# A change to a kernel

A Trainium2 kernel in raw Bass. Each change is traced through the code before it is run; then its result is given, and at the end why.

## The inputs

From the reference program:

~~~python
kernel_name = 'mk_perceiver_d1_seqx_r4_761e1c'
~~~

The reference program's inputs, by name, type and shape:

~~~text
x: float32 [2, 256, 256]
ctx_1024: float32 [2, 4096, 256]
L0_xattn_w_q: float32 [256, 256]
L0_xattn_w_kv: float32 [256, 32]
L0_xattn_w_concat: float32 [256, 256]
L0_attn_W_qkv: float32 [256, 3072]
L0_attn_b_qkv: float32 [3072]
L0_attn_W_out: float32 [1024, 256]
L0_attn_b_out: float32 [256]
L0_ffn_gate_w: float32 [16, 256]
L0_ffn_gate_bias: float32 [16]
L0_ffn_Wg: float32 [16, 128, 256]
L0_ffn_Wu: float32 [16, 128, 256]
L0_ffn_Wd: float32 [16, 256, 128]
L0_ffn_Ws_g: float32 [256, 256]
L0_ffn_Ws_u: float32 [256, 256]
L0_ffn_Ws_d: float32 [256, 256]
~~~

## The kernel

This version passes the check below. Parts that the changes do not touch are left out, as marked.

~~~python
from contextlib import ExitStack
import numpy as np
import concourse.bass as bass
from concourse import mybir
ALU = mybir.AluOpType
ACT = mybir.ActivationFunctionType
AX = mybir.AxisListType.X
F32 = mybir.dt.float32
BF16 = mybir.dt.bfloat16
I32 = mybir.dt.int32
F32R = mybir.dt.float32r
P = 128
B, L, D = 2, 256, 256
S = 4096
T = B * L // P
KD = D // P
XH, XD = 16, 16
KT = S // P
CW = 512
NCH = XH * L // CW
NBLK = CW // P
QUADS = KT // 4
VW = 32
AH, AD = 16, 64
DIM = AH * AD
NPAIR = AH // 2
AQ = KD * 2 * P
VG = 512
NCYC = NPAIR * B
E, I = 16, 128
NE = 2 + E
EU = KD * 2 * P
NG, TG, TOPK = 4, 2, 4
RU, RD, RG, RH = 4, 3, 3, 3
# ... lines 35 to 37 left out
FOR_EXP, FOR_MAX = slice(0, 64), slice(64, 128)
LEAD = NBLK + 1
SUMS_AT = 12
NPAIR_K = S // 1024
PRO = [("xT", 0), ("kv", 0, 0), ("qT", 0, 0), ("ks", 0, 0), ("ks", 0, 1), ("qs", 0), ("max", 0, 0, 0), ("max", 0, 1, 0),
# ... lines 43 to 47 left out
       ("qs", 5), ("rows", 0)]
LATER = [("kv", 1, 0), ("qs", 6), ("v", 1, 0), ("ks", 1, 0), ("ks", 1, 1), ("ks", 1, 2), ("ks", 1, 3), ("kv", 1, 1),
         ("qs", 7), ("ks", 1, 4), ("ks", 1, 5), ("ks", 1, 6), ("ks", 1, 7), ("v", 1, 1)]
NCHUNK = B * NCH
def placed():
# ... lines 53 to 55 left out
    for c in range(8, NCHUNK):
        at.setdefault((c - 2, 14), []).append(("qs", c))
    for g in range(1, NCHUNK):
        at.setdefault((g - 1, 30), []).append(("rows", g))
# ... lines 60 to 63 left out
AHEAD_OF = [(c, blk, kp) for c in range(1, NCHUNK) for blk in range(NBLK) for kp in range(NPAIR_K)][NPAIR_K:]
def pair_at(g, s):
    n = (g * KT + s) // 2
    return AHEAD_OF[n] if n < len(AHEAD_OF) else None
def turns():
    exp_turn, max_turn = {}, {}
    for what in PRO:
        ring = max_turn if what[0] == "max" else exp_turn
# ... lines 72 to 82 stand in the diff
EXP_TURN, MAX_TURN = turns()
CYCLES = [(p, b) for p in range(NPAIR - 2) for b in range(B)] + [(p, b) for b in range(B) for p in (NPAIR - 2, NPAIR - 1)]
CYCLE_OF = {pb: n for n, pb in enumerate(CYCLES)}
LAST_OF = [max(n for n, (p, b) in enumerate(CYCLES) if b == batch) for batch in range(B)]
def fills():
    at = {1: [("q", 1), ("v", 0, 2), ("k", 1), ("v", 0, 3)]}
# ... lines 89 to 100 left out
class Chain:
    def __init__(self, eng, sem):
        self.eng, self.sem, self.n, self.extra = eng, sem, 0, 0
# ... lines 104 to 109 left out
    def step(self, ins):
        self.n += 1
        ins.then_inc(self.sem, 1)
        self.eng.wait_ge(self.sem, self.extra + self.n)
def build(nc, x, ctxT, w_q, w_kv, w_cat, w_qk, w_v, b_qkv, w_out, b_out, gate_wT, gate_b, w_up, w_down, out):
    with ExitStack() as stack:
        def sb(name, shape, dt=F32):
            return stack.enter_context(nc.sbuf_tensor(name, shape, dt))
        def sem(name):
            return stack.enter_context(nc.semaphore(name))
        bank = [stack.enter_context(nc.psum_tensor(f"bank{i}", [P, 512], F32)) for i in range(4)]
        pairS = [stack.enter_context(nc.psum_tensor(f"pairS{i}", [P, 1024], F32)) for i in range(2)]
        ACC = bank[2]
# ... lines 123 to 129 stand in the diff
        xn = sb("xn", [P, T, D])
        xnT = sb("xnT", [P, KD, B * L])
        st6 = sb("st6", [P, T, 6])
        mv = sb("mv", [P, T, 2])
        rv = sb("rv", [P, T])
        ry = sb("ry", [P, T])
        rt = sb("rt", [P, T])
        wcat = sb("wcat", [P, KD, D])
        Pb = sb("Pb", [P, 4, 1024])
        O = sb("O", [P, T, D])
        wA = [sb(f"wA{i}", [P, AQ]) for i in range(2)]
        wO = [sb(f"wO{i}", [P, D]) for i in range(2)]
# ... lines 142 to 144 left out
        bqkv = sb("bqkv", [P, 3, NPAIR])
        bq8 = sb("bq8", [P, NPAIR])
        bo2 = sb("bo2", [1, 2, D])
        one_row = sb("one_row", [1, P])
        gwT = sb("gwT", [P, KD, E])
        gb = sb("gb", [P, E])
        cw = sb("cw", [P, T, NE])
        PT = Pb[:].rearrange("p a (c k) -> p (a c) k", k=512)
# ... lines 153 to 157 left out
        with ExitStack() as cross:
            def xb(name, shape, dt=F32):
                return cross.enter_context(nc.sbuf_tensor(name, shape, dt))
            identr = xb("identr", [P, P], F32R)
            ctx = [xb(f"ctx{i}", [P, KD, S // 2]) for i in range(2)]
            wq = xb("wq", [P, KD, D])
            wkv = xb("wkv", [P, KD, 2 * XD])
            kvh, kvl = xb("kvh", [P, 2, 512], F32R), xb("kvl", [P, 2, 512], F32R)
            qh, ql = xb("qh", [P, KD, B * L], F32R), xb("ql", [P, KD, B * L], F32R)
# ... lines 167 to 169 left out
            osum = xb("osum", [P, NBLK, XD + 1])
            kparts = [xb(f"kparts{b}", [P, S], F32R) for b in range(B)]
            qparts = xb("qparts", [P, B * XH * L], F32R)
            V = [xb(f"V{b}", [P, KT, VW]) for b in range(B)]
# ... lines 174 to 178 left out
        kTb = [sb(f"kTb{i}", [P, B * L]) for i in range(2)]
        wV = [sb(f"wV{i}", [P, KD * VG]) for i in range(2)]
        wVh, wVl = ([sb(f"{name}{i}", [P, KD * VG], F32R) for i in range(2)] for name in ("wVh", "wVl"))
        xh, xl = sb("xh", [P, KD, B * L], F32R), sb("xl", [P, KD, B * L], F32R)
        wAh, wAl = ([sb(f"{name}{i}", [P, AQ], F32R) for i in range(2)] for name in ("wAh", "wAl"))
        qb = [sb(f"qb{i}", [P, B * L]) for i in range(2)]
        vn = [sb(f"vn{i}", [P, T, VG]) for i in range(2)]
        wU = [sb(f"wU{i}", [P, EU]) for i in range(RU)]
        wD = [sb(f"wD{i}", [P, D]) for i in range(RD)]
        wUh, wUl = ([sb(f"{name}{i}", [P, EU], F32R) for i in range(RU)] for name in ("wUh", "wUl"))
        wDh, wDl = ([sb(f"{name}{i}", [P, D], F32R) for i in range(RD)] for name in ("wDh", "wDl"))
        hh, hl = ([sb(f"{name}{i}", [P, 512], F32R) for i in range(RH)] for name in ("hh", "hl"))
        x_in, wq_in, wkv_in = sem("x_in"), sem("wq_in"), sem("wkv_in")
        late_in = sem("late_in")
        ctx_in = [[sem(f"ctx_in{b}{s}") for s in range(2)] for b in range(B)]
# ... lines 194 to 199 stand in the diff
        wU_in = [sem(f"wU_in{i}") for i in range(RU)]
        wD_in = [sem(f"wD_in{i}") for i in range(RD)]
        out_done = sem("out_done")
        v_init, bq_done = sem("v_init"), sem("bq_done")
        ident_done, const_done = sem("ident_done"), sem("const_done")
        dve_chain, pool_chain = sem("dve_chain"), sem("pool_chain")
        ln_done, xnT_ps = sem("ln_done"), sem("xnT_ps")
        mparts_ready = sem("mparts_ready")
        pv_done = sem("pv_done")
        acc_saved, accT_ps = sem("acc_saved"), sem("accT_ps")
        o_done, oT_ps, oT_done, y_ps = sem("o_done"), sem("oT_ps"), sem("oT_done"), sem("y_ps")
        q_ps, k_ps, v_ps = sem("q_ps"), sem("k_ps"), sem("v_ps")
        q_moved, k_moved, v_moved = sem("q_moved"), sem("k_moved"), sem("v_moved")
        s_ps, s_max, s_exp, s_rcp, s_norm = sem("s_ps"), sem("s_max"), sem("s_exp"), sem("s_rcp"), sem("s_norm")
        pT_ps, pT_done, av_ps, aT_done, ao_ps = sem("pT_ps"), sem("pT_done"), sem("av_ps"), sem("aT_done"), sem("ao_ps")
        wO_used = sem("wO_used")
        gate_ps, cw_done, gate_exp = sem("gate_ps"), sem("cw_done"), sem("gate_exp")
        xh_done, xl_done = sem("xh_done"), sem("xl_done")
        wA_hi, wA_lo, wV_hi, wV_lo = sem("wA_hi"), sem("wA_lo"), sem("wV_hi"), sem("wV_lo")
        wU_hi, wU_lo, wD_hi, wD_lo, hT_hi, hT_lo = (sem(n) for n in ("wU_hi", "wU_lo", "wD_hi", "wD_lo",
                                                                     "hT_hi", "hT_lo"))
        up_ps, sil_done, hT_done, down_ps, down_read = (sem("up_ps"), sem("sil_done"), sem("hT_done"),
                                                        sem("down_ps"), sem("down_read"))
# ... lines 223 to 226 left out
        def _(sp):
# ... lines 228 to 236 left out
            for s in range(2):
                sp.wait_ge(exp_filled, EXP_TURN["kv", 0, s] + 1)
# ... lines 239 to 247 left out
            sp.dma_start(bqkv[:], b_qkv).then_inc(late_in, 16)
# ... lines 249 to 252 left out
            sp.wait_ge(exp_filled, EXP_TURN["kv", 1, 1] + 1)
# ... lines 254 to 287 left out
        def _(pool):
            ch = Chain(pool, pool_chain)
            TT, CP = nc.gpsimd.tensor_tensor, nc.gpsimd.tensor_copy
# ... lines 291 to 302 left out
            CP(identr[:], ident[:]).then_inc(pick_done, 1)
# ... lines 304 to 308 left out
            for c in range(NCHUNK):
# ... lines 310 to 312 left out
                if c >= 2:
                    pool.wait_ge(exp_filled, EXP_TURN["rows", c - 2] + 1)
# ... lines 315 to 361 left out
        def _(pe):
            mm, tr = nc.tensor.matmul, nc.tensor.transpose
            def batch_T(src, b, dst):
                for k in range(KD):
                    for t in range(2):
                        last = tr(dst[:, k * L + t * P:k * L + (t + 1) * P],
                                  src[:, 2 * b + t, k * P:(k + 1) * P], ident[:])
                return last
            def norm_batch_T(n, b, dst):
                pe.wait_ge(ln_done, n)
                batch_T(xn, b, dst).then_inc(xnT_ps, 1)
            known = [0, 0]
            def have(what):
                if EXP_TURN[what] + 1 > known[0]:
                    known[0] = EXP_TURN[what] + 1
                    pe.wait_ge(exp_free, known[0])
                if what in HALVED and HALVED.index(what) + 1 > known[1]:
                    known[1] = HALVED.index(what) + 1
                    pe.wait_ge(low_done, known[1])
            def exp_bank(what):
                n = EXP_TURN[what]
                if n >= 3:
                    have(AT_TURN[n - 3])
                return EXP[n % 3]
            def max_bank(what):
                n = MAX_TURN[what]
                if n >= 2:
                    pe.wait_ge(max_free, n - 1)
                return pairS[n % 2]
            def x_T(b):
                dst = exp_bank(("xT", b))
                pe.wait_ge(ln_done, b + 1)
                batch_T(xn, b, dst).then_inc(exp_filled, 1)
            def q_T(m, b):
                dst = exp_bank(("qT", m, b))
                if m == 0:
                    have(("xT", b))
                    if b == 0:
                        pe.wait_ge(wq_in, 16)
                for k in range(KD):
                    last = mm(dst[:, 0:L], wq[:, k, m * P:(m + 1) * P], xnT[:, k, b * L:(b + 1) * L],
                              start=(k == 0), stop=(k == KD - 1))
                last.then_inc(exp_filled, 1)
            def kv_proj(b, s):
                dst = exp_bank(("kv", b, s))
# ... lines 407 to 409 left out
                for k in range(KD):
                    for j in range(4):
                        last = mm(dst[32 * j:32 * j + 32, :], wkv[:, k, :],
                                  ctx[s][:, k, j * 512:(j + 1) * 512],
                                  start=(k == 0), stop=(k == KD - 1))
                last.then_inc(exp_filled, 1)
            def k_rows(b, t):
                dst, n, j = exp_bank(("ks", b, t)), 2 * b + t // 4, t % 4
                have(("kv", b, t // 4))
                if b + t == 0:
                    pe.wait_ge(pick_done, 1)
                mm(dst[:], pickK[0][:, j, :], kvh[:, n % 2, :], start=True, stop=False)
                mm(dst[:], pickK[1][:, j, :], kvl[:, n % 2, :], start=False, stop=True).then_inc(exp_filled, 1)
            def v_rows_of(b, s):
                dst, n = exp_bank(("v", b, s)), 2 * b + s
                have(("kv", b, s))
                for t in range(4):
                    cols = slice(t * P, (t + 1) * P)
                    mm(dst[:, cols], kvh[:, n % 2, cols], identr[:], start=True, stop=False)
                    last = mm(dst[:, cols], kvl[:, n % 2, cols], identr[:], start=False, stop=True)
                last.then_inc(exp_filled, 1)
            def q_rows(c):
                dst, b = exp_bank(("qs", c)), c // NCH
                for i in range(2):
                    h = 2 * (c % NCH) + i
                    have(("qT", h // 8, b))
                    src = slice(b * L, (b + 1) * L)
                    mm(dst[:, i * L:(i + 1) * L], pickQ[0][:, h % 8, :], qh[:, h // 8, src], start=True, stop=False)
                    last = mm(dst[:, i * L:(i + 1) * L], pickQ[1][:, h % 8, :], ql[:, h // 8, src],
                              start=False, stop=True)
                last.then_inc(exp_filled, 1)
            def max_rows(c):
                dst = exp_bank(("rows", c))
                pe.wait_ge(mparts_ready, c + 1)
                for i in range(NBLK):
                    last = mm(dst[0:98, i * P:(i + 1) * P], mparts[c % 2][:, i, :], identr[:], start=True, stop=True)
                last.then_inc(exp_filled, 1)
            turn_of = {"xT": x_T, "qT": q_T, "kv": kv_proj, "ks": k_rows, "v": v_rows_of, "qs": q_rows,
                       "rows": max_rows}
            def max_ready(c, blk, kp):
                for i in range(2):
                    have(("ks", c // NCH, 2 * kp + i))
                have(("qs", c))
                return max_bank(("max", c, blk, kp))
            def max_half(c, blk, kp, i, dst, rows):
                at, k = c * CW + blk * P, (2 * kp + i) * 512
                last = mm(dst[:, i * 512:(i + 1) * 512], qparts[rows, at:at + P],
# ... lines 457 to 467 stand in the diff
                cols = slice(side * L, (side + 1) * L)
                for j in range(4):
                    t = 4 * v + j
                    last = mm(ACC[32 * j:32 * j + 32, cols], V[g // NCH][:, t, :], PT[:, t % 8, cols],
                              start=(v == 0 and side == 0), stop=(v == QUADS - 1 and side == 1))
                if side:
                    last.then_inc(pv_done, 1)
            def sums(g, dst):
                pe.wait_ge(acc_saved, g + 1)
                for i in range(NBLK):
                    last = tr(dst[:, i * P:(i + 1) * P], accS[:, i * P:(i + 1) * P], ident[:])
# ... lines 479 to 488 stand in the diff
                pe.wait_ge(oT_done, b + 1)
# ... lines 490 to 496 stand in the diff
            for what in PRO:
                if what[0] == "max":
                    dst = max_ready(*what[1:])
                    for i in range(2):
                        max_half(*what[1:], i, dst, (FOR_EXP, FOR_MAX)[i])
                else:
                    turn_of[what[0]](*what[1:])
            pe.wait_ge(const_done, 1)
# ... lines 505 to 518 stand in the diff
                        have(("rows", g))
# ... lines 520 to 533 stand in the diff
                        if s >= 4:
                            weighted(g, s // 4 - 1, side)
                        elif g:
                            weighted(g - 1, QUADS - 1, side)
            G = NCHUNK
            PJ, SB, PTB, AOB, OUTB = [half[0], half[1]], [half[2], half[3]], XB[0], XB[1], [ACC, MISC]
            def project(dst, terms):
                for k in range(KD):
                    for n, (left, right) in enumerate(terms(k)):
                        last = mm(dst, left, right, start=(k == 0 and n == 0), stop=(k == KD - 1 and n == 2))
                return last
            def rows_of(p, which, dst, cols, done):
                def terms(k):
                    c = slice((k * 2 + which) * P, (k * 2 + which + 1) * P)
                    return ((wAh[p % 2][:, c], xh[:, k, cols]), (wAh[p % 2][:, c], xl[:, k, cols]),
                            (wAl[p % 2][:, c], xh[:, k, cols]))
                pe.wait_ge(wA_lo, p + 1)
                project(dst, terms).then_inc(done, 1)
            def values(what, dst):
                g, t = what[1:]
                tok = slice(t * P, (t + 1) * P)
                def terms(k):
                    c = slice(k * VG, (k + 1) * VG)
                    return ((xh[:, k, tok], wVh[g][:, c]), (xl[:, k, tok], wVh[g][:, c]), (xh[:, k, tok], wVl[g][:, c]))
                pe.wait_ge(wV_lo, g + 1)
                project(dst, terms).then_inc(v_ps, 1)
            def bank_moved(what):
                if what[0] == "v":
                    pe.wait_ge(v_moved, V_ORDER.index(what) + 1)
                else:
                    pe.wait_ge(q_moved if what[0] == "q" else k_moved, what[1] + 2)
            def fill(what):
# ... lines 566 to 568 left out
                if what[0] == "v":
                    values(what, PJ[n % 2])
                elif what[0] == "q":
                    rows_of(what[1], 0, PJ[n % 2], slice(0, B * L), q_ps)
                else:
                    rows_of(what[1], 1, PJ[n % 2], slice(0, B * L), k_ps)
            def attn_scores(n):
                p, b = CYCLES[n]
                moved = n + 1 if p == 0 else p + 2
                pe.wait_ge(q_moved, moved)
                pe.wait_ge(k_moved, moved)
                if n:
                    pe.wait_ge(s_exp, 2 * n)
                for hf in range(2):
                    q0 = b * L + hf * P
                    for h in range(2):
                        r = slice(64 * h, 64 * h + 64)
                        last = mm(SB[h][:, hf * L:(hf + 1) * L], qb[p % 2][r, q0:q0 + P],
                                  kTb[p % 2][r, b * L:(b + 1) * L], start=True, stop=True)
                        if hf:
                            last.then_inc(s_ps, 1)
            def attn_T(u):
                pe.wait_ge(s_norm, u + 1)
                if u:
                    pe.wait_ge(pT_done, u)
                for kt in range(2):
                    for hf in range(2):
                        last = tr(PTB[:, kt * L + hf * P:kt * L + (hf + 1) * P],
                                  sp_[:, u % 4, hf * L + kt * P:hf * L + (kt + 1) * P], ident[:])
                last.then_inc(pT_ps, 1)
            def attn_out(n):
                p, b = CYCLES[n]
                pe.wait_ge(pT_done, 2 * n + 2)
                pe.wait_ge(v_moved, V_ORDER.index(("v", p // 4, 2 * b + 1)) + 1)
                if p:
                    pe.wait_ge(aT_done, CYCLE_OF[p - 1, b] + 1)
                for kt in range(2):
                    for h in range(2):
                        r = slice(64 * h, 64 * h + 64)
                        c = (p % 4) * P + 64 * h
                        last = mm(AOB[r, b * L:(b + 1) * L], vn[p // 4][:, 2 * b + kt, c:c + 64],
                                  spT[:, h, kt * L:(kt + 1) * L], start=(kt == 0), stop=(kt == 1))
                last.then_inc(av_ps, 1)
            def out_product(n):
                p, b = CYCLES[n]
                pe.wait_ge(aT_done, n + 1)
                pe.wait_ge(wO_in[p % 2], 16 * (p // 2 + 1))
                for t in (2 * b, 2 * b + 1):
                    last = mm(OUTB[b][:, (t % 2) * D:(t % 2 + 1) * D], aT[p % 2][:, t * P:(t + 1) * P],
                              wO[p % 2][:], start=False, stop=False, skip_group_check=True)
                last.then_inc(wO_used, 1)
            def begin_out(o):
# ... lines 621 to 646 stand in the diff
            rows_of(0, 0, PJ[0][:, second], second, q_ps)
            rows_of(0, 1, PJ[1][:, second], second, k_ps)
            attn_scores(1)
            for what in FILLS[1]:
                fill(what)
            attn_out(0)
            for n in range(2, NCYC):
                attn_scores(n)
                attn_T(2 * n - 2)
# ... lines 656 to 658 left out
                attn_T(2 * n - 1)
# ... lines 660 to 664 left out
            attn_T(2 * n - 2)
            out_product(n - 2)
            attn_T(2 * n - 1)
            attn_out(n - 1)
            out_product(n - 1)
            GU, DB = [(half[0], half[1]), (half[2], half[3]), (bank[0], bank[1])], [ACC, MISC]
            def gate(b):
                for t in (2 * b, 2 * b + 1):
                    for k in range(KD):
                        for n, xt in enumerate((xh, xl)):
                            last = mm(ACC[:, t * E:(t + 1) * E], xt[:, k, t * P:(t + 1) * P].bitcast(F32), gwT[:, k, :],
                                      start=(k == 0 and n == 0), stop=(k == KD - 1 and n == 1))
                return last
            def up(e, cols=slice(0, B * L)):
# ... lines 679 to 681 left out
                for w, dst in enumerate(GU[e % RG]):
                    for k in range(KD):
                        c = slice((k * 2 + w) * P, (k * 2 + w + 1) * P)
                        for n, (wt, xt) in enumerate(((wUh, xh), (wUh, xl), (wUl, xh))):
                            last = mm(dst[:, cols], wt[e % RU][:, c], xt[:, k, cols],
                                      start=(k == 0 and n == 0), stop=(k == KD - 1 and n == 2))
                if cols.stop == B * L:
                    last.then_inc(up_ps, 1)
            def down(e):
# ... lines 691 to 694 left out
                for b in range(B):
# ... lines 696 to 699 left out
                    for t in (2 * b, 2 * b + 1):
                        for n, (ht, wt) in enumerate(((hh, wDh), (hh, wDl), (hl, wDh))):
                            last = mm(DB[b][:, (t % 2) * D:(t % 2 + 1) * D], ht[e % RH][:, t * P:(t + 1) * P],
                                      wt[e % RD][:], start=(n == 0 and e != 1 and t % 2 == 0),
                                      stop=(n == 2 and e != 0 and t % 2 == 1), skip_group_check=True)
                    last.then_inc(down_ps, 1)
            norm_batch_T(5, 0, ACC)
            pe.wait_ge(xl_done, 3)
            up(0, first)
            up(1, first)
            norm_batch_T(6, 1, MISC)
            up(2, first)
# ... lines 712 to 714 left out
            for e in range(RG):
                up(e, second)
# ... lines 717 to 721 left out
            down(NE - 1)
        @block.scalar
        def _(act):
            A = nc.scalar.activation
            def batch_move(b, src):
# ... lines 727 to 733 stand in the diff
                return EXP[n % 3][:]
            def x_move(b):
                batch_move(b, filled(("xT", b))).then_inc(exp_free, 1)
            def q_high(m, b):
                src = filled(("qT", m, b))
                A(qh[:, m, b * L:(b + 1) * L], src[:, 0:L], ACT.Copy).then_inc(exp_free, 1)
            def kv_high(b, s):
                src = filled(("kv", b, s))
                A(kvh[:, (2 * b + s) % 2, :], src, ACT.Copy).then_inc(exp_free, 1)
            def k_move_rows(b, t):
                src = filled(("ks", b, t))
                if b + t == 0:
                    act.wait_ge(dve_const, 1)
                A(kparts[b][:, t * 512:(t + 1) * 512], src, ACT.Identity, bias=ones_at[:, 0:1]).then_inc(exp_free, 1)
            def v_move_rows(b, s):
                src = filled(("v", b, s))
# ... lines 750 to 752 left out
                A(V[b][:, s * 16:(s + 1) * 16, 0:XD].rearrange("p (j t) c -> p j t c", t=4),
                  nat[:, :, :, XD:2 * XD], ACT.Copy).then_inc(exp_free, 1)
            def q_move_rows(c):
                src = filled(("qs", c))
                A(qparts[:, c * CW:(c + 1) * CW], src, ACT.Copy).then_inc(exp_free, 1)
            def max_move(c):
                src = filled(("rows", c))
                if c == NCHUNK - 1:
                    A(qparts[96:98, c * CW:(c + 1) * CW], src[96:98, :], ACT.Copy)
                A(qparts[32:34, c * CW:(c + 1) * CW], src[32:34, :], ACT.Copy).then_inc(exp_free, 1)
            move_of = {"xT": x_move, "qT": q_high, "kv": kv_high, "ks": k_move_rows, "v": v_move_rows,
# ... lines 764 to 770 stand in the diff
                if what[0] != "max":
                    move_of[what[0]](*what[1:])
            for g in range(NCHUNK):
                for s in range(KT):
                    for what in BETWEEN.get((g, s), ()):
# ... lines 776 to 791 stand in the diff
                A(vn[what[1]][:, what[2], :], src, ACT.Copy).then_inc(v_moved, 1)
            def fill_move(what):
                src = PJ[PJ_TURN[what] % 2]
                if what[0] == "q":
                    q_move(what[1], slice(0, B * L), what[1] + 2, src)
                elif what[0] == "v":
                    v_move(what, src)
            def exps(u):
# ... lines 800 to 802 left out
                for hf in range(2):
                    last = A(sp_[:, u % 4, hf * L:(hf + 1) * L], SB[u % 2][:, hf * L:(hf + 1) * L], ACT.Exp,
                             bias=smx[:, u % 4, hf:hf + 1], accum_out=sden[:, u % 4, hf:hf + 1])
                last.then_inc(s_exp, 1)
            def out_move(n):
# ... lines 808 to 811 left out
                cols = slice(b * L, (b + 1) * L)
                A(aT[p % 2][:, cols], XB[1][:, cols], ACT.Identity, bias=bqkv[:, 2, p:p + 1]).then_inc(aT_done, 1)
            def high_proj(p):
                act.wait_ge(wA_in[p % 2], 16 * (p // 2 + 1))
                act.wait_ge(k_ps, p if p >= 3 else 2)
                act.wait_ge(wA_lo, p - 1)
                A(wAh[p % 2][:], wA[p % 2][:], ACT.Copy).then_inc(wA_hi, 1)
            def high_up(e):
# ... lines 820 to 822 left out
                A(wUh[e % RU][:], wU[e % RU][:], ACT.Copy).then_inc(wU_hi, 1)
            def high_down(e):
                act.wait_ge(wD_in[e % RD], 16 * (e // RD + 1))
                if e >= RD:
                    act.wait_ge(down_ps, 2 * (e - RD) + 2)
                A(wDh[e % RD][:], wD[e % RD][:], ACT.Copy).then_inc(wD_hi, 1)
            def high_x(n, cols, src):
                act.wait_ge(xnT_ps, n)
# ... lines 831 to 847 stand in the diff
                if n >= 2:
                    out_move(n - 2)
                exps(2 * n)
                for what in now[:1 if n > 1 else 2]:
                    fill_move(what)
# ... lines 853 to 862 left out
            high_x(3, first, ACC[:])
            high_x(4, second, MISC[:])
            G = [half[0], half[2], bank[0][:]]
            def silu(e):
# ... lines 867 to 869 left out
                A(hsil[e % 2], G[e % RG], ACT.Silu).then_inc(sil_done, 1)
            def high_hidden(e):
# ... lines 872 to 874 left out
                A(hh[e % RH][:], hT[e % 2], ACT.Copy).then_inc(hT_hi, 1)
            act.wait_ge(gate_ps, 1)
            A(Pb[:, 3, 0:T * E], ACC[:, 0:T * E], ACT.Exp, scale=-1.0).then_inc(gate_exp, 1)
# ... lines 878 to 885 left out
        def _(dve):
            ch = Chain(dve, dve_chain)
            TT, TS, CP = nc.vector.tensor_tensor, nc.vector.tensor_scalar, nc.vector.tensor_copy
            STT = nc.vector.scalar_tensor_tensor
            def norm_begin(tiles):
# ... lines 891 to 897 left out
                ch.step(TS(rv[:, c], mv[:, c, 1], EPS, None, ALU.add))
                ch.step(TS(ry[:, c].bitcast(I32), rv[:, c].bitcast(I32), -0.5, RSQRT_MAGIC, ALU.mult, ALU.add))
            def norm_root(tiles, times):
                c = slice(tiles[0], tiles[-1] + 1)
                for _ in range(times):
                    ch.step(TT(rt[:, c], ry[:, c], ry[:, c], ALU.mult))
                    ch.step(STT(out=rt[:, c], in0=rt[:, c], scalar=-0.5, in1=rv[:, c], op0=ALU.mult, op1=ALU.mult))
                    ch.step(STT(out=ry[:, c], in0=rt[:, c], scalar=1.5, in1=ry[:, c], op0=ALU.add, op1=ALU.mult))
            def norm_end(tiles):
                for t in tiles:
                    ins = TS(xn[:, t, :], xs[:, t, :], mv[:, t, 0:1], ry[:, t:t + 1], ALU.subtract, ALU.mult)
                ins.then_inc(ln_done, 1)
            def layer_norm(tiles):
                norm_begin(tiles)
                norm_root(tiles, 3)
                norm_end(tiles)
            def add_batch(b, src):
                flat = xs[:].rearrange("p t d -> p (t d)")[:, b * 512:(b + 1) * 512]
# ... lines 916 to 926 stand in the diff
            def x_low(n, src):
                b = (n - 1) % 2
                cols = slice(b * L, (b + 1) * L)
                dve.wait_ge(xh_done, n)
                TT(xl[:, :, cols], src.rearrange("p (k n) -> p k n", k=KD), xh[:, :, cols].bitcast(F32), ALU.subtract
                   ).then_inc(xl_done, 1)
            def x_parts(src):
                dve.wait_ge(xnT_ps, 1)
                CP(xh[:, :, 0:L], src.rearrange("p (k n) -> p k n", k=KD)).then_inc(xh_done, 1)
                x_low(1, src)
            def low_part(what):
                n = EXP_TURN[what]
                if what[0] == "qT":
                    m, cols = what[1], slice(what[2] * L, (what[2] + 1) * L)
                    dst, high, src = ql[:, m, cols], qh[:, m, cols], EXP[n % 3][:, 0:L]
# ... lines 942 to 944 left out
                dve.wait_ge(exp_free, n + 1)
                TT(dst, src, high.bitcast(F32), ALU.subtract).then_inc(low_done, 1)
            def row_max(c, blk, kp):
                n = MAX_TURN["max", c, blk, kp]
                dve.wait_ge(max_filled, n + 1)
                nc.vector.reduce_max(mxp[:, c % 2 * NBLK + blk, kp:kp + 1], pairS[n % 2][:], AX).then_inc(max_free, 1)
                if (blk, kp) == (NBLK - 1, NPAIR_K - 1):
                    block_max(c, n)
            def block_max(c, n):
                dve.wait_ge(max_free, n + 1)
# ... lines 955 to 958 left out
            def sums_rows(g, src, done):
                b, c = g // NCH, g % NCH
                quarters = src.rearrange("p (i k c) -> p i c k", i=NBLK, k=4)
                ch.step(nc.vector.reduce_sum(osum[:], quarters[:, :, 0:XD + 1, :], AX))
                ch.step(nc.vector.reciprocal(oden[:], osum[:, :, XD]))
                den = oden[:].rearrange("p (h t o) -> p h t o", t=2, o=1)
                dst = O[:, 2 * b:2 * b + 2, c * 2 * XD:(c + 1) * 2 * XD].rearrange("p t (h d) -> p h t d", h=2)
                TT(dst, osum[:, :, 0:XD].rearrange("p (h t) d -> p h t d", t=2), den.broadcast_to([P, 2, 2, XD]),
                   ALU.mult).then_inc(done, 1)
            dve.wait_ge(x_in, 16)
            layer_norm(range(0, 2))
            for b in range(B):
                nc.vector.memset(V[b][:], 0.0).then_inc(v_init, 1)
                dve.wait_ge(v_init, 2 * b + 1)
                nc.vector.memset(V[b][:, :, XD:XD + 1], 1.0).then_inc(v_init, 1)
            dve.wait_ge(ident_done, 1)
            both = ident[:].rearrange("p (a c) -> p a c", a=2)[:, :, 32:34]
            nc.vector.tensor_reduce(out=ones_at[:], in_=both, op=ALU.add, axis=mybir.AxisListType.XY
# ... lines 977 to 979 left out
            for what in PRO:
                if what[0] == "max":
                    row_max(*what[1:])
                elif what in HALVED:
                    low_part(what)
            for g in range(NCHUNK):
                for s in range(KT):
                    if s == 2 and g == NCHUNK - 1:
                        oT_move()
                        for i in range(2):
                            high(wAh[i], wA[i], wA_in[i], wA_hi)
                        close(0)
# ... lines 992 to 1000 stand in the diff
                    for what in BETWEEN.get((g, s), ()):
                        if what in HALVED:
                            low_part(what)
                    if s % 2 == 0 and pair_at(g, s):
                        row_max(*pair_at(g, s))
            PJ, SB = [half[0], half[1]], [half[2], half[3]]
            def k_move(p, cols, n, src):
# ... lines 1008 to 1014 stand in the diff
                                        op=ALU.max, axis=AX, negate=True).then_inc(s_max, 1)
            def reciprocals(u):
                dve.wait_ge(s_exp, u + 1)
                nc.vector.reciprocal(srd[:, u % 4, :], sden[:, u % 4, :]).then_inc(s_rcp, 1)
            def pT_move(u):
                dve.wait_ge(pT_ps, u + 1)
                if u >= 2:
                    dve.wait_ge(av_ps, u // 2)
# ... lines 1023 to 1031 stand in the diff
            close(1)
            reciprocals(1)
# ... lines 1034 to 1040 stand in the diff
                    pT_move(2 * n - 2)
                row_max(2 * n + 1)
                reciprocals(2 * n)
                now = FILLS.get(n, ())
                for what in now[:1 if n > 1 else 4]:
                    if what[0] == "k":
                        k_move(what[1], slice(0, B * L), what[1] + 2, PJ[PJ_TURN[what] % 2])
                if n > 1:
                    pT_move(2 * n - 1)
                    for what in now[1:]:
                        if what[0] == "k":
                            k_move(what[1], slice(0, B * L), what[1] + 2, PJ[PJ_TURN[what] % 2])
# ... lines 1053 to 1055 left out
            add_batch(0, ACC[:])
# ... lines 1057 to 1063 left out
            add_batch(1, MISC[:])
# ... lines 1065 to 1068 left out
            dve.wait_ge(ln_done, 6)
            ch.step(TT(xs[:], xs[:], xn[:], ALU.add))
            x_low(4, MISC[:])
            U, DB = [half[1], half[3], bank[1][:]], [ACC, MISC]
# ... lines 1073 to 1077 left out
            def add_expert(e):
# ... lines 1079 to 1081 left out
                for t in range(T):
                    if t % 2 == 0:
                        dve.wait_ge(down_ps, 2 * e + t // 2 + 1)
                    ins = nc.vector.scalar_tensor_tensor(out=xs[:, t, :], in0=DB[t // 2][:, (t % 2) * D:(t % 2 + 1) * D],
                                                         scalar=cw[:, t, cw_e], in1=xs[:, t, :], op0=ALU.mult, op1=ALU.add)
# ... lines 1087 to 1092 left out
            ch.step(TS(sg, sg, 1.0, None, ALU.add))
# ... lines 1094 to 1096 left out
            ch.step(TT(c3, s3, gb[:].unsqueeze(1).broadcast_to([P, T, E]), ALU.add))
# ... lines 1098 to 1105 left out
            TT(gs, hi[:, :, 0], hi[:, :, 1], ALU.add)
            ch.step(TT(g2, hi, lo, ALU.add))
# ... lines 1108 to 1120 left out
            ch.step(TS(gr, gr, float(TG) - 0.5, None, ALU.is_lt))
# ... lines 1122 to 1126 left out
            ch.step(TS(pen, Pb[:, 3, 240:256], -1.0, BIG, ALU.add, ALU.mult))
# ... lines 1128 to 1155 left out
def kernel(x, ctx_1024, L0_xattn_w_q, L0_xattn_w_kv, L0_xattn_w_concat, L0_attn_W_qkv, L0_attn_b_qkv, L0_attn_W_out,
# ... lines 1157 to 1165 left out
    bqkv = a(L0_attn_b_qkv).reshape(3, NPAIR, P).transpose(2, 0, 1)
# ... lines 1167 to 1169 left out
        return np.stack([up(g), up(u)], axis=3).reshape(-1, P, KD * 2 * I)
# ... lines 1171 to 1189 left out
~~~

## The check

Each version is built for the chip and then run in the instruction-level simulator with its race detector on. The run must end, and the outputs must be finite and agree with the reference within bounds. A version can fail by a data race, a semaphore race, a deadlock, NaN or inf, wrong values, a read of memory that it has not written, or a refusal by the build. The simulator fills memory that was never written with NaN and refuses most reads of bytes that still belong to an earlier tile. The race detector takes semaphore waits and drains, with what follows from them, as order. Queue order serves between TensorE's matmuls and transposes, except in the row-tile case below; on another engine it does not order a compute instruction's write after an earlier compute instruction's read, whatever the distance. It also counts as data races, when nothing orders them, two engines on one PSUM bank and 32-partition quadrant, reads included; two matmuls from different row tiles of one tiling mode into one bank and quadrant; and two Pool instructions in which different Q7 cores both read or both write the same 16 partitions, the cores being counted from each operand's start partition. A wait on an engine's compute instruction covers its earlier compute instructions. Most reads of SBUF or PSUM bytes last written under another tensor's name are refused, padding included.

## Change 1, to the kernel above

~~~diff
--- before.py
+++ after.py
@@ -72,11 +72,12 @@
         ring[what] = len(ring)
     for g in range(NCHUNK):
         for s in range(KT):
-            if s == SUMS_AT and g:
+            if s == SUMS_AT and g and g < NCHUNK - 1:
                 max_turn["sums", g - 1] = len(max_turn)
             for what in BETWEEN.get((g, s), ()):
                 exp_turn[what] = len(exp_turn)
-            exp_turn["s", g, s] = len(exp_turn)
+            if g < NCHUNK - 1:
+                exp_turn["s", g, s] = len(exp_turn)
             if s % 2 == 0 and pair_at(g, s):
                 max_turn[("max", *pair_at(g, s))] = len(max_turn)
     return exp_turn, max_turn
@@ -123,7 +124,6 @@
         MISC = bank[3]
         EXP = [bank[0], bank[1], MISC]
         XB = [bank[0], bank[1]]
-        OFF = pairS[(MAX_TURN["sums", NCHUNK - 2] + 1) % 2]
         half = [pairS[0][:, 0:512], pairS[0][:, 512:1024], pairS[1][:, 0:512], pairS[1][:, 512:1024]]
         ident = sb("ident", [P, P])
         xs = sb("xs", [P, T, D])
@@ -194,6 +194,7 @@
         x1_in = sem("x1_in")
         exp_filled, exp_free = sem("exp_filled"), sem("exp_free")
         max_filled, max_free = sem("max_filled"), sem("max_free")
+        two_filled, two_free = sem("two_filled"), sem("two_free")
         low_done, pick_done = sem("low_done"), sem("pick_done")
         mneg_ready, dve_const = sem("mneg_ready"), sem("dve_const")
         wA_in, wV_in, wO_in = ([sem(f"{n}_in{i}") for i in range(2)] for n in ("wA", "wV", "wO"))
@@ -457,11 +458,16 @@
                           kparts[c // NCH][rows, k:k + 512], start=True, stop=True)
                 if i:
                     last.then_inc(max_filled, 1)
-            def scores(g, s, dst, rows):
-                mm(dst[:], kparts[g // NCH][rows, s * P:(s + 1) * P], qparts[rows, g * CW:(g + 1) * CW],
-                   start=True, stop=True).then_inc(exp_filled, 1)
+            def scores(g, s, dst, rows, done):
+                last = mm(dst, kparts[g // NCH][rows, s * P:(s + 1) * P], qparts[rows, g * CW:(g + 1) * CW],
+                          start=True, stop=True)
+                if done is not None:
+                    last.then_inc(done, 1)
             def weighted(g, v, side):
-                have(("s", g, 4 * v + 3))
+                if g < NCHUNK - 1:
+                    have(("s", g, 4 * v + 3))
+                else:
+                    pe.wait_ge(two_free, 2 * v + 2)
                 have(("v", g // NCH, v // 4))
                 if v == 0 and g:
                     pe.wait_ge(acc_saved, g)
@@ -479,10 +485,10 @@
                 return last
             def close_T(b):
                 if b == 0:
-                    pe.wait_ge(max_free, MAX_TURN["sums", NCHUNK - 2])
+                    have(("s", NCHUNK - 2, KT - 1))
                 else:
-                    pe.wait_ge(o_done, 1)
-                batch_T(O, b, OFF[:, 0:512] if b == 0 else bank[1]).then_inc(oT_ps, 1)
+                    pe.wait_ge(o_done, 2)
+                batch_T(O, b, bank[1] if b == 0 else half[1]).then_inc(oT_ps, 1)
             def close_product(b):
                 if b == 0:
                     pe.wait_ge(late_in, 16 * 6)
@@ -490,7 +496,7 @@
                 for t in range(2):
                     for k in range(KD):
                         tok = b * L + t * P
-                        last = mm((OFF[:, 512:1024] if b == 0 else MISC)[:, t * D:(t + 1) * D], xnT[:, k, tok:tok + P],
+                        last = mm((MISC if b == 0 else half[0])[:, t * D:(t + 1) * D], xnT[:, k, tok:tok + P],
                                   wcat[:, k, :], start=(k == 0), stop=(k == KD - 1))
                 last.then_inc(y_ps, 1)
             pe.wait_ge(ident_done, 1)
@@ -505,14 +511,16 @@
             pe.wait_ge(dve_const, 1)
             for g in range(NCHUNK):
                 for s in range(KT):
-                    if s == SUMS_AT and g:
+                    if s == SUMS_AT and g == NCHUNK - 1:
+                        sums(g - 1, bank[0]).then_inc(accT_ps, 1)
+                    elif s == SUMS_AT and g:
                         sums(g - 1, max_bank(("sums", g - 1))).then_inc(max_filled, 1)
                     if s == 2 and g == NCHUNK - 1:
                         close_T(0)
                     if s == 8 and g == NCHUNK - 1:
                         close_product(0)
                     if s == 20 and g == NCHUNK - 1:
-                        norm_batch_T(3, 0, OFF)
+                        norm_batch_T(3, 0, bank[1])
                     for what in BETWEEN.get((g, s), ()):
                         turn_of[what[0]](*what[1:])
                     if s == 0:
@@ -520,14 +528,18 @@
                     have(("ks", g // NCH, s // 4))
                     ahead = pair_at(g, s)
                     if g == NCHUNK - 1 and s % 2 == 0:
-                        here, there = exp_bank(("s", g, s)), exp_bank(("s", g, s + 1))
-                        scores(g, s, here, FOR_EXP)
-                        scores(g, s + 1, there, FOR_MAX)
+                        n, dst = s // 2, pairS[s // 2 % 2]
+                        if n >= 2:
+                            pe.wait_ge(two_free, n - 1)
+                        else:
+                            pe.wait_ge(max_free, len(MAX_TURN))
+                        scores(g, s, dst[:, 0:512], FOR_EXP, None)
+                        scores(g, s + 1, dst[:, 512:1024], FOR_MAX, two_filled)
                     elif g < NCHUNK - 1:
                         dst = exp_bank(("s", g, s))
                         if ahead and s % 2 == 0:
                             pair = max_ready(*ahead)
-                        scores(g, s, dst, FOR_EXP)
+                        scores(g, s, dst[:], FOR_EXP, exp_filled)
                         if ahead:
                             max_half(*ahead, s % 2, pair, FOR_MAX)
                     for side in (APART if g == NCHUNK - 1 else SIDES_AT[s // 4]).get(s % 4, ()):
@@ -621,26 +633,29 @@
                 mm(o[:], one_row[:], bo2[:].rearrange("o j n -> o (j n)"), start=True, stop=False,
                    skip_group_check=True)
             first, second = slice(0, L), slice(L, 2 * L)
-            pe.wait_ge(max_free, len(MAX_TURN))
             pe.wait_ge(xl_done, 1)
-            rows_of(0, 0, PJ[0][:, first], first, q_ps)
-            rows_of(0, 1, PJ[1][:, first], first, k_ps)
-            values(("v", 0, 0), SB[0])
+            pe.wait_ge(o_done, 1)
+            rows_of(0, 0, bank[0][:, first], first, q_ps)
+            rows_of(0, 1, bank[1][:, first], first, k_ps)
             for side in range(2):
                 weighted(G - 1, QUADS - 1, side)
-            values(("v", 0, 1), SB[1])
-            sums(G - 1, bank[0]).then_inc(accT_ps, 1)
+            pe.wait_ge(ln_done, 3)
+            values(("v", 0, 0), MISC[:])
+            sums(G - 1, half[0]).then_inc(accT_ps, 1)
+            pe.wait_ge(q_moved, 1)
+            values(("v", 0, 1), bank[0][:])
             begin_out(ACC)
             close_T(1)
-            pe.wait_ge(v_moved, 2)
             attn_scores(0)
             close_product(1)
-            values(("v", 1, 0), bank[0][:])
-            values(("v", 1, 1), bank[1][:])
+            values(("v", 1, 0), bank[1][:])
+            pe.wait_ge(v_moved, 1)
+            values(("v", 1, 1), MISC[:])
+            pe.wait_ge(v_moved, 2)
+            attn_T(0)
             pe.wait_ge(v_moved, 3)
-            attn_T(0)
+            norm_batch_T(4, 1, bank[1])
             pe.wait_ge(v_moved, 4)
-            norm_batch_T(4, 1, bank[1])
             begin_out(MISC)
             attn_T(1)
             pe.wait_ge(xl_done, 2)
@@ -727,7 +742,7 @@
                 return A(xnT[:, :, b * L:(b + 1) * L], src.rearrange("p (k n) -> p k n", k=KD), ACT.Copy)
             def close_move(b):
                 act.wait_ge(oT_ps, b + 1)
-                batch_move(b, bank[1][:]).then_inc(oT_done, 1)
+                batch_move(b, half[1]).then_inc(oT_done, 1)
             def filled(what):
                 n = EXP_TURN[what]
                 act.wait_ge(exp_filled, n + 1)
@@ -764,7 +779,9 @@
                        "qs": q_move_rows, "rows": max_move}
             def sums_move(g):
                 act.wait_ge(pv_done, g * QUADS + QUADS)
-                if g:
+                if g == NCHUNK - 1:
+                    act.wait_ge(accT_ps, 1)
+                elif g:
                     act.wait_ge(max_filled, MAX_TURN["sums", g - 1] + 1)
                 A(accS[:], ACC[:], ACT.Copy).then_inc(acc_saved, 1)
             for what in PRO:
@@ -776,16 +793,21 @@
                         move_of[what[0]](*what[1:])
                     if s == 5 and g:
                         sums_move(g - 1)
-                    src, quad = filled(("s", g, s)), g * QUADS + s // 4
+                    quad = g * QUADS + s // 4
                     if s % 4 == 0 and quad >= 2:
                         act.wait_ge(pv_done, quad - 1)
-                    A(PT[:, s % 8, :], src, ACT.Exp, scale=1.0 / np.sqrt(XD)).then_inc(exp_free, 1)
+                    if g < NCHUNK - 1:
+                        A(PT[:, s % 8, :], filled(("s", g, s)), ACT.Exp, scale=1.0 / np.sqrt(XD)).then_inc(exp_free, 1)
+                    elif s % 2 == 0:
+                        act.wait_ge(two_filled, s // 2 + 1)
+                        A(PT[:, s % 8:s % 8 + 2, :], pairS[s // 2 % 2][:].rearrange("p (a k) -> p a k", a=2), ACT.Exp,
+                          scale=1.0 / np.sqrt(XD)).then_inc(two_free, 1)
             PJ, SB = [half[0], half[1]], [half[2], half[3]]
             def q_move(p, cols, n, src):
                 act.wait_ge(q_ps, n)
                 if p >= 2:
                     act.wait_ge(s_ps, 4 * p - 4)
-                A(qb[p % 2][:, cols], src[:, cols], ACT.Identity, bias=bq8[:, p:p + 1], scale=1.0 / np.sqrt(AD)
+                A(qb[p % 2][:, cols], src, ACT.Identity, bias=bq8[:, p:p + 1], scale=1.0 / np.sqrt(AD)
                   ).then_inc(q_moved, 1)
             def v_move(what, src):
                 act.wait_ge(v_ps, V_ORDER.index(what) + 1)
@@ -831,17 +853,17 @@
                 A(xh[:, :, cols], src.rearrange("p (k n) -> p k n", k=KD), ACT.Copy).then_inc(xh_done, 1)
             first, second = slice(0, L), slice(L, 2 * L)
             act.wait_ge(bq_done, 1)
-            q_move(0, first, 1, PJ[0])
+            q_move(0, first, 1, bank[0][:, first])
             sums_move(NCHUNK - 1)
-            v_move(("v", 0, 0), SB[0])
-            v_move(("v", 0, 1), SB[1])
+            v_move(("v", 0, 0), MISC[:])
+            v_move(("v", 0, 1), bank[0][:])
             close_move(1)
             exps(0)
-            v_move(("v", 1, 0), bank[0][:])
+            v_move(("v", 1, 0), bank[1][:])
             exps(1)
-            v_move(("v", 1, 1), bank[1][:])
+            v_move(("v", 1, 1), MISC[:])
             high_x(2, second, bank[1][:])
-            q_move(0, second, 2, PJ[0])
+            q_move(0, second, 2, PJ[0][:, second])
             high_proj(2)
             for n in range(1, NCYC):
                 now = FILLS.get(n, ())
@@ -916,11 +938,11 @@
                 ch.step(TT(flat, src, flat, ALU.add))
             def close(b):
                 dve.wait_ge(y_ps, b + 1)
-                add_batch(b, OFF[:, 512:1024] if b == 0 else MISC[:])
+                add_batch(b, MISC[:] if b == 0 else half[0])
                 layer_norm(range(2 * b, 2 * b + 2))
             def oT_move():
                 dve.wait_ge(oT_ps, 1)
-                CP(xnT[:, :, 0:L], OFF[:, 0:512].rearrange("p (k n) -> p k n", k=KD)).then_inc(oT_done, 1)
+                CP(xnT[:, :, 0:L], bank[1][:].rearrange("p (k n) -> p k n", k=KD)).then_inc(oT_done, 1)
             def high(dst, full, here, done):
                 dve.wait_ge(here, 16)
                 CP(dst[:], full[:]).then_inc(done, 1)
@@ -992,9 +1014,12 @@
                         for i in range(2):
                             high(wVh[i], wV[i], wV_in[i], wV_hi)
                     if s == 20 and g == NCHUNK - 1:
-                        x_parts(OFF[:, 0:512])
+                        x_parts(bank[1][:])
                         TS(bq8[:], bqkv[:, 0, :], 1.0 / np.sqrt(AD), None, ALU.mult).then_inc(bq_done, 1)
-                    if s == SUMS_AT and g:
+                    if s == SUMS_AT and g == NCHUNK - 1:
+                        dve.wait_ge(accT_ps, 1)
+                        sums_rows(g - 1, bank[0][:], o_done)
+                    elif s == SUMS_AT and g:
                         n = MAX_TURN["sums", g - 1]
                         dve.wait_ge(max_filled, n + 1)
                         sums_rows(g - 1, pairS[n % 2][:, 0:512], max_free)
@@ -1008,7 +1033,7 @@
                 dve.wait_ge(k_ps, n)
                 if p >= 2:
                     dve.wait_ge(s_ps, 4 * p - 4)
-                TS(kTb[p % 2][:, cols], src[:, cols], bqkv[:, 1, p:p + 1], None, ALU.add).then_inc(k_moved, 1)
+                TS(kTb[p % 2][:, cols], src, bqkv[:, 1, p:p + 1], None, ALU.add).then_inc(k_moved, 1)
             def row_max(u):
                 dve.wait_ge(s_ps, u + 1)
                 nc.vector.tensor_reduce(out=smx[:, u % 4, :], in_=SB[u % 2].rearrange("p (h k) -> p h k", h=2),
@@ -1023,9 +1048,9 @@
                 CP(spT[:, u % 2, :], XB[0][:]).then_inc(pT_done, 1)
             first, second = slice(0, L), slice(L, 2 * L)
             dve.wait_ge(late_in, 16 * 6)
-            k_move(0, first, 1, PJ[1])
-            dve.wait_ge(accT_ps, 1)
-            sums_rows(NCHUNK - 1, bank[0][:], o_done)
+            k_move(0, first, 1, bank[1][:, first])
+            dve.wait_ge(accT_ps, 2)
+            sums_rows(NCHUNK - 1, half[0], o_done)
             row_max(0)
             row_max(1)
             reciprocals(0)
@@ -1034,7 +1059,7 @@
             pT_move(0)
             x_low(2, bank[1][:])
             pT_move(1)
-            k_move(0, second, 2, PJ[1])
+            k_move(0, second, 2, PJ[1][:, second])
             for n in range(1, NCYC):
                 row_max(2 * n)
                 if n > 1:
~~~

### Trace

1. Hunks in order.
- `turns`: no ("sums", 14) max turn, no ("s", 15, s) exp turns.
- `OFF` removed; semaphores `two_filled`, `two_free` added.
- `scores` takes `done`; `weighted` of chunk 15 waits `two_free`.
- `close_T`, `close_product`: batch 0 uses bank[1], MISC; batch 1 uses half[1], half[0].
- PE loop: `sums(14)` into bank[0] on `accT_ps`; norm transpose into bank[1]; chunk-15 scores into pairS.
- PE prologue after the loop: q, k into bank[0], bank[1]; values into MISC, bank[0], bank[1], MISC; `sums(15)` into half[0]; waits changed.
- ACT: `close_move`, `sums_move`, double-width Exp, move sources.
- DVE: `close`, `oT_move`, `x_parts`, `sums_rows`, `k_move` sources.

2. Numbers: NCH = 8, NCHUNK = 16, KT = 32, QUADS = 8. half[0], half[1] are the two banks of pairS[0]; half[2], half[3] (SB) those of pairS[1]. AHEAD_OF holds 240 − 4 = 236 pairs, so the last falls at g = 14, s = 22 (n = 235). Chunk 15 has no max turns. The last "rows" turn is at (14, 30), the last "qs" at (13, 14).

3. Chunk-15 scores. Pair n = s//2 goes into pairS[n % 2]. FOR_EXP writes the first bank and FOR_MAX the second, so the two row tiles never share a bank. Pairs 0 and 1 wait `max_free >= len(MAX_TURN)`. DVE increments once per max turn and once per `sums_rows` for g − 1 = 0..13; `sums_rows(14)` now increments `o_done` and has left the table too, so the count matches. Pair 2 waits `two_free >= 1` (Exp of pair 0, same tensor), pair 15 waits 14 (pair 13). `two_filled` hangs on the second matmul, and the Trainium skill ("PSUM — Partial Sum Buffer") states matmuls complete in program order, so it covers both. ACT waits `two_filled >= n + 1`.

4. `weighted(15, v)` needs tiles 4v..4v+3, pairs 2v and 2v+1: `two_free >= 2v + 2`; v = 7 gives 16, the total. It is issued at s ≥ 4v + 4, after both pairs. PT overwrite: at s = 0 quad = 120 waits `pv_done >= 119`, at s = 4 waits 120, met by `weighted(14, 7)` issued at s < 4. The s = 2 Exp follows the s = 0 wait. Slices s % 8 : s % 8 + 2 end at 8 at most. No cycle here.

5. `close_T(0)` at s = 2 into bank[1], an EXP bank. `have(("s", 14, 31))` waits `exp_free` for the last exp turn, so ACT has left bank[0], bank[1] and MISC. Are the batch-0 columns of O written? They come from `sums_rows(0..7)`, counted in `max_free`, and the wait for `len(MAX_TURN)` at s = 0 precedes. That wait replaces the removed one.

6. `close_product(0)` into MISC waits `oT_done >= 1` (DVE `oT_move` read bank[1]); DVE `close(0)` reads MISC after `y_ps >= 1`. `norm_batch_T(3, 0, bank[1])` waits `ln_done >= 3`, issued by DVE after both reads, so they are covered. `x_parts` reads bank[1] after `xnT_ps >= 1`.

7. `sums_move` wait for accS. Inside the loop it is called with g − 1 ≤ 14; `sums_move(14)` looks up ("sums", 13), which exists. `sums_move(15)` waits `accT_ps >= 1`, the transposes of `sums(14)` that read accS. `sums(14, bank[0])` waits `acc_saved >= 15` and follows step 5's `have`. DVE reads bank[0] after `accT_ps >= 1` and makes `o_done` 1.

8. Prologue, bank by bank.
- bank[0]: q write after `o_done >= 1`; `q_move` after `q_ps >= 1`; v(0,1) after `q_moved >= 1`; `attn_T(0)` after `v_moved >= 2`.
- MISC: v(0,0) after `ln_done >= 3`; v(1,1) after `v_moved >= 1`; `begin_out(MISC)` after `v_moved >= 4`.
- bank[1]: k write after `xl_done >= 1` (`x_low(1)`); `k_move` reads; v(1,0) follows `attn_scores(0)`, which waits `k_moved >= 1`; `norm_batch_T(4)` after `v_moved >= 3`.
- V order of issue stays (0,0), (0,1), (1,0), (1,1), matching `v_ps` counts 1..4.

9. pairS after the loop. `weighted(15, 7)` waits `two_free >= 16`, so ACT's last Exp is done before `sums(15, half[0])`, `close_T(1)` and `attn_scores(0)`. The removed `v_moved >= 2` guarded SB, which no longer holds values. DVE reads half[0] after `accT_ps >= 2`, making `o_done` 2; `close_T(1)` waits 2 before writing half[1] and before `close_product(1)` overwrites half[0]. half[1] is a different bank from half[0]. `begin_out(ACC)` follows `sums(15)`'s `acc_saved >= 16`.

10. Can `rows_of(0, 0, PJ[0][:, second])` meet DVE's `close(1)` read of half[0]? `norm_batch_T(4)` earlier waits `ln_done >= 4`, incremented at the end of `close(1)`. half[1] was read by `close_move(1)`, covered by `oT_done >= 2` in `close_product(1)`. Both are ordered. The ("q", 1) fill into PJ keeps its earlier context; its guard lines are left out.

11. Deadlock walk of the prologue. PE waits `q_moved >= 1` after `sums(15)`; ACT's `q_move` needs `bq_done` and `q_ps >= 1`, both earlier. `sums_move(15)` needs `pv_done >= 128`, issued before `sums(15)`. v_move(0,0), (0,1) need `v_ps` 1, 2, issued before `close_T(1)`. DVE: `k_move`, `accT_ps >= 2`, `o_done` 2, then `row_max(0)` on `s_ps`. ACT `close_move(1)` feeds `close_product(1)`; `exps(0)`, v_move(1,0), `exps(1)`, v_move(1,1) need only `attn_scores(0)` and `v_ps` 3, 4, all issued before `attn_T(0)`. DVE `close(1)` needs `y_ps >= 2`. `pT_move(0)` reads bank[0] before `attn_T(1)`'s `pT_done >= 1`. Every wait has an earlier producer.

12. `oT_done`: DVE increments first; ACT's increment follows `oT_ps >= 2`, itself behind PE's wait for 1. `o_done` and `accT_ps` each have one incrementing engine. New Exp operand: [128, 2, 512] fp32 across two banks of one tensor; the Trainium skill ("Advanced Engine Details and Errata") says trn2 can read several PSUM banks in one instruction, and output and input shapes agree. `q_move` and `k_move` callers with whole PJ banks pass 512 columns against `slice(0, 512)`.

13. Row-tile alternation: within pairS[i] each bank always receives the same row tile in chunk 15, and earlier `max_half` writes by FOR_MAX into the first bank are ordered through `max_filled`, DVE's read and `max_free`. `attn_scores` puts h = 0 in half[2], h = 1 in half[3], after `two_free >= 16`.

14. No fault was followed to a failure. The riskiest new access is `close_product(1)` overwriting half[0] after DVE's `sums_rows(15)` read, closed by `pe.wait_ge(o_done, 2)`; next is bank[0] reuse, closed by `o_done >= 1` and `q_moved >= 1`. Parts of BETWEEN, APART and `fill` are left out. The forecast is a pass.

Verdict before the run: it passes the check (chance of passing: 82 in 100).

### Result

The version passed the check.

## Why change 1 passed

A near version failed with a data race:

~~~text
PsumBankConflict: PSUM bank conflict (core 0): Activation READ(bank0) and the earlier PE WRITE(bank0) both use PSUM bank 0, partitions 0-31, and nothing orders them: the earlier instruction is PE instruction #2364 and engine Activation is only synchronized with PE instructions through #2358.
Prior Instruction I-3778 :  PE Matmult out=[dt.float32@bank0_set+256:[[512, 128], [1, 256]]] in=[dt.float32r@xh_set+512:[[1024, 128], [1, 256]], dt.float32r@wAl0_set+384:[[512, 128], [1, 128]]] start_tensor_calc=False stop_tensor_calc=True tile_size=(128, 128) tile_position=(0, 0)  update:S[k_ps]++1
[cut]
~~~

From that version to this one:

~~~diff
--- before.py
+++ after.py
@@ -637,5 +637,5 @@
             pe.wait_ge(o_done, 1)
             rows_of(0, 0, bank[0][:, first], first, q_ps)
-            rows_of(0, 1, bank[0][:, second], first, k_ps)
+            rows_of(0, 1, bank[1][:, first], first, k_ps)
             for side in range(2):
                 weighted(G - 1, QUADS - 1, side)
@@ -643,14 +643,16 @@
             values(("v", 0, 0), MISC[:])
             sums(G - 1, half[0]).then_inc(accT_ps, 1)
-            values(("v", 0, 1), bank[1][:])
+            pe.wait_ge(q_moved, 1)
+            values(("v", 0, 1), bank[0][:])
             begin_out(ACC)
             close_T(1)
             attn_scores(0)
             close_product(1)
-            values(("v", 1, 0), bank[0][:])
+            values(("v", 1, 0), bank[1][:])
             pe.wait_ge(v_moved, 1)
             values(("v", 1, 1), MISC[:])
+            pe.wait_ge(v_moved, 2)
+            attn_T(0)
             pe.wait_ge(v_moved, 3)
-            attn_T(0)
             norm_batch_T(4, 1, bank[1])
             pe.wait_ge(v_moved, 4)
@@ -855,8 +857,8 @@
             sums_move(NCHUNK - 1)
             v_move(("v", 0, 0), MISC[:])
-            v_move(("v", 0, 1), bank[1][:])
+            v_move(("v", 0, 1), bank[0][:])
             close_move(1)
             exps(0)
-            v_move(("v", 1, 0), bank[0][:])
+            v_move(("v", 1, 0), bank[1][:])
             exps(1)
             v_move(("v", 1, 1), MISC[:])
@@ -1047,5 +1049,5 @@
             first, second = slice(0, L), slice(L, 2 * L)
             dve.wait_ge(late_in, 16 * 6)
-            k_move(0, first, 1, bank[0][:, second])
+            k_move(0, first, 1, bank[1][:, first])
             dve.wait_ge(accT_ps, 2)
             sums_rows(NCHUNK - 1, half[0], o_done)
~~~

The tightest place is the first q and k projections after the chunk loop. ACT's `q_move(0, first, 1, bank[0][:, first])` waits for `q_ps` 1 (and `bq_done`), while PE goes straight on to the k matmuls. The version holds because `rows_of(0, 1, bank[1][:, first], first, k_ps)` sends k to another bank, and `k_move` reads it there.

The near version wrote k to `bank[0][:, second]`. The message's prior instruction is that group's last matmul: `bank0_set+256`, 256 columns, `update:S[k_ps]++1`, weights at `wAl0_set+384` = (1·2+1)·128. The message is cut before naming the Activation read, but the code leaves only `q_move`. ACT is synchronized through #2358, six instructions before #2364, which matches the k group's KD·3 = 6 matmuls after `q_ps`. ACT's next read of bank[0] in that version, a `v_move`, waits on `v_ps` for a group issued after k.

For what the two accesses share, the message names only the bank and the partitions. The Trainium skill ("PSUM — Partial Sum Buffer") states the rule: two engines on one bank and quadrant at the same time collide even at disjoint columns. On trn2 that raises `PSUM_COLLISION`, and colliding reads mostly return wrong data. The kernel before the change kept q and k apart in `PJ[0]` and `PJ[1]`.

bank[0] is next written by `values(("v", 0, 1), bank[0][:])`, behind `pe.wait_ge(q_moved, 1)`; dropping that wait is not run. bank[1] is free for k through `pe.wait_ge(xl_done, 1)`. The pass is a simulator result only.

The trace in hindsight. The forecast was right. Step 8 decided it: the bank-by-bank walk placed q in bank[0] and k in bank[1], each reuse behind a wait. It never named that separation as a risk, and step 14 ranked `close_product(1)` first.

Step 11 is false in saying the exps "need only `attn_scores(0)` and `v_ps` 3, 4": `exps` also reads `smx`, written by DVE's `row_max`, which increments `s_max`.

Left-out lines carried step 4 (`APART`), step 5 ("the last exp turn" needs `BETWEEN` empty in chunk 15), step 8 (`V_ORDER`), step 10 (`fill`'s guard) and step 11 (`exps`' waits). The pass settles these for the simulator.

To carry over. When a change reassigns PSUM destinations in raw Bass, list per bank every TensorE write issued after the increment that releases an ACT or DVE reader. Each must go to another bank or quadrant, or be ordered with that reader, as by a wait of the write for the reader or of the reader for the write, since disjoint columns of one bank and quadrant still collide.
